# A change to a kernel

A Trainium2 kernel in raw Bass. Each change is traced through the code before it is run; then its result is given, and at the end why.

## The inputs

From the reference program:

~~~python
kernel_name = 'mk_macaron_d2_jaxref_r8_fcd4b0'
~~~

The reference program's inputs, by name, type and shape:

~~~text
L0_attn_x: float32 [16, 256, 128]
L0_attn_Wq: float32 [256, 128]
L0_attn_bq: float32 [256]
L0_attn_Wk: float32 [256, 128]
L0_attn_bk: float32 [256]
L0_attn_Wv: float32 [128, 128]
L0_attn_bv: float32 [128]
L0_attn_Wo: float32 [128, 128]
L0_attn_bo: float32 [128]
L0_attn_head_norm_w: float32 [16, 8]
L0_attn_lq1: float32 [16, 8]
L0_attn_lk1: float32 [16, 8]
L0_attn_lq2: float32 [16, 8]
L0_attn_lk2: float32 [16, 8]
L0_ffn_router_w: float32 [8, 128]
L0_ffn_experts_bias: float32 [8]
L0_ffn_w1: float32 [8, 128, 256]
L0_ffn_w3: float32 [8, 128, 256]
L0_ffn_w2: float32 [8, 256, 128]
L0_ffn_sw1: float32 [1, 128, 256]
L0_ffn_sw3: float32 [1, 128, 256]
L0_ffn_sw2: float32 [1, 256, 128]
L1_attn_q_w: float32 [128, 128]
L1_attn_k_w: float32 [128, 128]
L1_attn_v_w: float32 [128, 128]
L1_attn_o_w: float32 [128, 128]
L1_attn_cs_w1: float32 [32, 128]
L1_attn_cs_b1: float32 [32]
L1_attn_cs_w2: float32 [16, 32]
L1_attn_cs_b2: float32 [16]
L1_attn_decay_params: float32 [16, 8]
L1_ffn_ln_gamma: float32 [128]
L1_ffn_ln_beta: float32 [128]
L1_ffn_fc1_q: int32 [128, 512]
L1_ffn_fc1_scales: float32 [1, 512]
L1_ffn_fc1_bias: float32 [512]
L1_ffn_fc2_q: int32 [512, 128]
L1_ffn_fc2_scales: float32 [4, 128]
L1_ffn_fc2_bias: float32 [128]
~~~

## The kernel

This version passes the check below. Parts that the changes do not touch are left out, as marked.

~~~python
from contextlib import ExitStack
import numpy as np
import concourse.bass as bass
from concourse import mybir
F32 = mybir.dt.float32
F32R = mybir.dt.float32r
F16 = mybir.dt.float16
BF16 = mybir.dt.bfloat16
I32 = mybir.dt.int32
ALU = mybir.AluOpType
ACT = mybir.ActivationFunctionType
AX = mybir.AxisListType
P = 128
TG = 4
GN = TG * P
# ... lines 16 to 18 left out
SLOT = 256
# ... lines 20 to 28 left out
        self.engine, self.sem, self.n = engine, sem, 0
# ... lines 30 to 42 left out
    def sem(self, name):
        sem = self.nc.alloc_semaphore(f"{self.prefix}_{name}")
        self.sems.append(sem)
        return sem
# ... lines 47 to 50 left out
def wait_apart(engine, sem, value, made):
    if not isinstance(value, int):
        value = engine.compute_val(value)
        engine.wait_ge(made, 1)
    engine.wait_ge(sem, value)
class Steps:
    def __init__(self, engine, sem, per_round):
        self.engine, self.sem, self.per_round = engine, sem, per_round
    def begin(self, g):
        self.g, self.k = g, 0
    def __call__(self, instruction, apart=None):
# ... lines 62 to 70 left out
class ExpertWeights:
    def __init__(self, nc, ctx, w, tiles):
        self.w = w
        D, E = w["router_T"].shape
        NE, H = E + 1, w["w1"].shape[2]
        NC = H // P
        nm = Names(nc, ctx, "exp")
# ... lines 78 to 85 left out
        self.earlier = nm.sb("earlier", [P, P], F16)
# ... lines 87 to 100 left out
        self.before = nm.sb("before", [P, P], F32)
# ... lines 102 to 118 left out
def sorted_moe(nc, tag, x, ident, neghalf, made, ew, first_layer, fetched_here, x_in=None, later=None, deq=None, ahead=0, fetch=None, begin=None):
# ... lines 120 to 164 left out
    with ExitStack() as ctx:
        nm = Names(nc, ctx, tag)
# ... lines 167 to 247 left out
        xT_ready = nm.sem("xT_ready")
# ... lines 249 to 379 left out
        def _(a):
# ... lines 381 to 383 left out
            def normalise(g):
                a.wait_ge(shift_ready, g - ahead + 1)
                if g - ahead >= 2:
                    a.wait_ge(xn_lo, g - 1)
                for t in range(TG):
                    n = g * TG + t
                    last = nc.scalar.activation(xn[:, g % 2, t], x[:, n], ACT.Identity, bias=shift[:, n:n + 1], scale=rstd[:, n:n + 1])
                last.then_inc(xn_ready, 1)
# ... lines 392 to 407 left out
            def shared_high(g):
                for c in range(NC):
# ... lines 410 to 413 left out
                    nc.scalar.activation(h_hi[:, n % HR], h[:, c], ACT.Copy).then_inc(s_hi, 1)
# ... lines 415 to 419 left out
            def item_high(i):
# ... lines 421 to 423 left out
                nc.scalar.activation(h_hi[:, i % HR], h[:, i % 2], ACT.Copy).then_inc(hi_ready, 1)
            def keep_y(s):
# ... lines 426 to 429 left out
                nc.scalar.activation(y_sb[:, s % YR].rearrange("p j d -> p (j d)"), o_ps[:, i % 2, 0:J * P], ACT.Copy).then_inc(y_ready, 1)
            order = [E] + list(range(E)) if first_layer else []
            if begin:
                a.wait_ge(made, 1)
# ... lines 434 to 471 left out
        def _(dve):
# ... lines 473 to 560 left out
            def split_down(part):
                dve.wait_ge(down_in, 32)
                step(nc.vector.tensor_copy(ew.down_hi[:, part], down[:, part]))
                nc.vector.tensor_tensor(ew.down_lo[:, part], down[:, part], ew.down_hi[:, part], ALU.subtract).then_inc(down_split, 1)
# ... lines 565 to 594 left out
            def dequantize():
                q1, q2, s1, s2, cols = later.q1, later.q2, later.s1, later.s2, later.cols
# ... lines 597 to 599 left out
                nc.vector.tensor_scalar(w1g[:], w1[:], cols[:, 0:1], None, ALU.mult).then_inc(deq_own, 1)
# ... lines 601 to 606 left out
                nc.vector.tensor_tensor(deq.bias1[:], b_ps[:, 0:deq.NC], cols[:, 2:2 + deq.NC], ALU.add).then_inc(bias1_ready, 1)
# ... lines 608 to 757 left out
        def _(pe):
            def transpose_x(g):
                pe.wait_ge(xn_lo, g - ahead + 1)
                if g - ahead >= 2:
                    pe.wait_ge(xT_ready, g - 1)
# ... lines 763 to 767 left out
            def router_product(g):
                pe.wait_ge(xT_ready, g - ahead + 1)
                if g > ahead:
                    pe.wait_ge(rows_ready, sum(end <= g for _, end in BATCHES))
                for t in range(TG):
                    cols = slice(t * P, (t + 1) * P)
# ... lines 774 to 790 left out
            def shared_up(g):
                for c in range(NC):
                    n = g * NC + c
                    for which, ps, done in ((0, g_ps, s_g), (1, u_ps, s_u)):
                        if n >= 2:
                            pe.wait_ge(s_act if which == 0 else s_h, n - 1)
                        cols = slice(c * P, (c + 1) * P)
# ... lines 798 to 800 left out
            def shared_down(g):
# ... lines 802 to 804 left out
                for t in range(TG):
                    n = 0
                    cols = slice(t * P, (t + 1) * P)
# ... lines 808 to 859 left out
            def half_down(k):
# ... lines 861 to 863 left out
                for j in range(J):
                    n = 0
                    for c in range(NC):
                        cols = slice(c * SLOT + j * P, c * SLOT + (j + 1) * P)
# ... lines 868 to 872 left out
            def expert_down(s):
# ... lines 874 to 877 left out
                for j in range(J):
                    n = 0
                    for c in range(NC):
                        cols = slice(c * SLOT + j * P, c * SLOT + (j + 1) * P)
# ... lines 882 to 955 left out
        nm = Names(nc, ctx, "fetched")
# ... lines 957 to 960 left out
class DiffWeights:
    def __init__(self, nc, ctx, w):
        self.w = w
        nm = Names(nc, ctx, "later")
        D, QKV = w["wqkv"].shape
        HD = w["rope_cos"].shape[2]
# ... lines 967 to 988 left out
class LastWeights:
# ... lines 990 to 992 left out
        NF, (D, CS) = w["wv_f"].shape[0], w["cs_w1T"].shape
        nm = Names(nc, ctx, "last")
# ... lines 995 to 998 left out
        self.cols = nm.sb("cols", [P, 2 + F // P], F32)
# ... lines 1000 to 1008 left out
    def load(self, sp):
# ... lines 1010 to 1014 left out
        sp.dma_start(self.cols[:], w["ffn1_cols"]).then_inc(self.ffn_in, 16)
# ... lines 1016 to 1027 left out
        nm = Names(nc, ctx, "deq")
# ... lines 1029 to 1039 left out
        nm = Names(nc, ctx, "next")
# ... lines 1041 to 1051 left out
def quantized_ffn(nc, tag, x, ident, neghalf, made, w, out_tiles=None, stored=None, ew=None, fetch=None, following=None):
    NC = w.NC
    NG = x.shape[1] // TG - 1
    with ExitStack() as ctx:
        nm = Names(nc, ctx, tag)
# ... lines 1057 to 1139 left out
        def _(a):
            def high(g):
# ... lines 1142 to 1144 left out
                nc.scalar.activation(hT_hi[:, g % 2], t_ps[:], ACT.Copy).then_inc(hT_hi_ready, 1)
# ... lines 1146 to 1150 left out
            def keep_x(g):
                a.wait_ge(keep_ready, g + 1)
                a.wait_ge(hn_ready, g + 1)
                for t in range(TG):
                    xt = x[:, g * TG + t]
# ... lines 1156 to 1167 left out
        def _(dve):
# ... lines 1169 to 1201 left out
            def normalise(g):
                dve.wait_ge(r01_ready, g + 1)
                if g >= 1:
                    dve.wait_ge(hT_in_psum, g)
                for t in range(TG):
                    last = nc.vector.tensor_scalar(hn[:, t], x[:, g * TG + t], mv[:, g % 2, t, 0:1], r01[:, g % 2, t:t + 1],
                                                   ALU.subtract, ALU.mult)
                last.then_inc(hn_ready, 1)
# ... lines 1210 to 1277 left out
        def _(pe):
# ... lines 1279 to 1294 left out
            def down(g):
# ... lines 1296 to 1301 left out
                for t in range(TG):
                    cols = slice(t * P, (t + 1) * P)
# ... lines 1304 to 1316 left out
def diff_attention(nc, tag, x, ident, neghalf, made, later, ew, routed):
    HEADS, HD = 16, 8
    MAPS = 2 * HEADS
    CH = MAPS // 4
    S = 2 * P
# ... lines 1322 to 1327 left out
    QKV = 3 * MAPS * HD - MAPS * HD // 2
    QK = MAPS * HD
    PARTS = ((0, QK), (QK, QKV))
    LO = 32
    SCALE = HD ** -0.5
    PACK = 32
    USED = 3 * HD + 1
    LATE = P - USED + 1
# ... lines 1336 to 1341 stand in the diff
        nm = Names(nc, ctx, tag)
        qkv_bias, wo_bias, head_w, lam_in = later.qkv_bias, later.wo_bias, later.head_w, later.lam_in
        rope_cos, rope_sin = later.rope_cos, later.rope_sin
        wqkv_hi = nm.sb("wqkv_hi", [P, QKV], F16)
        wqkv_lo = nm.sb("wqkv_lo", [P, QKV], F16)
# ... lines 1347 to 1358 left out
        xT_hi = nm.sb("xT_hi", [P, S], F16)
        xT_lo = nm.sb("xT_lo", [P, S], F16)
        two_ones = nm.sb("two_ones", [P, P], F16)
        wo_rows = nm.sb("wo_rows", [P, P], F16)
        v_new = nm.sb("v_new", [P, 2, HEADS, HD], F32)
        v = nm.sb("v", [P, 2, 2, HEADS, PACK], F32)
        by_cos = nm.sb("by_cos", [P, 2, 2 * MAPS, HD], F32)
        by_sin = nm.sb("by_sin", [P, 2 * MAPS, HD], F32)
        rot = by_cos
# ... lines 1368 to 1388 left out
        on = osq
        onT = nm.sb("onT", [P, S], F32)
# ... lines 1391 to 1393 left out
        m_ps = nm.ps("m_ps", [P, 2, 512], F32)
# ... lines 1395 to 1397 left out
        if routed:
# ... lines 1399 to 1416 left out
            r_ps = m_ps[:, 1, 0:TG * E].rearrange("p (t e) -> p t e", e=E)
            c_ps = m_ps[:, 1, 0:(TG + 1) * E].rearrange("p (t e) -> p t e", e=E)
# ... lines 1419 to 1422 left out
        prepared = nm.sem("prepared")
# ... lines 1424 to 1431 left out
        rstd_ready = nm.sem("rstd_ready")
        xn_ready = nm.sem("xn_ready")
# ... lines 1434 to 1440 stand in the diff
        pack_hi = nm.sem("pack_hi")
        pack_lo = nm.sem("pack_lo")
# ... lines 1443 to 1449 left out
        peakT_ready = nm.sem("peakT_ready")
# ... lines 1451 to 1460 left out
        o_weighted = nm.sem("o_weighted")
# ... lines 1462 to 1468 left out
        onT_ready = nm.sem("onT_ready")
# ... lines 1470 to 1473 left out
        n_xn_ready = nm.sem("n_xn_ready")
# ... lines 1475 to 1502 left out
        def below(b, n):
            return isinstance(b, int) and b < n
# ... lines 1505 to 1510 left out
        def _(sp):
# ... lines 1512 to 1516 left out
            def spread_triangles(b):
                wait_apart(sp, packT_ready, b * 4 + 4, made)
# ... lines 1519 to 1525 left out
            def peaks(b, i):
                first, n, cols = ((0, CH, slice(P, S)), (0, CH // 2, slice(0, P)), (CH // 2, CH // 2, slice(0, P)))[i]
                sp.wait_ge(peakT_ready, b * 3 + i + 1)
                if i == 1:
                    sp.wait_ge(tri_ready, (b + 1) * 128)
                for c in range(n):
                    sp.dma_start(qT[USED - 1::PACK, b % 3, first + c, cols], peakT[i][4 * c:4 * c + 4]).then_inc(peaks_in[i], 16)
# ... lines 1533 to 1541 left out
            def keys(A, B, C, D, par):
# ... lines 1543 to 1546 left out
                for half in range(2):
# ... lines 1548 to 1550 left out
                    wait_apart(sp, packT_ready, A * 4 + (4 if half else 1), made)
                    if C is not None:
                        wait_apart(sp, st_ready, C * STEPS + HALF * (half + 1), made)
# ... lines 1554 to 1570 left out
        def _(pool):
# ... lines 1572 to 1594 left out
            def keep_v(b, par):
                new = v_new[:].rearrange("p j h d -> p (j h) d")
                to = v[:, par].rearrange("p j h w -> p (j h) w")
                nc.gpsimd.tensor_copy(to[:, :, HD + 1:2 * HD + 1], new)
                nc.gpsimd.tensor_tensor(v[:, par, :, :, 0:HD], v_new[:],
                                        branch[:].unsqueeze(1).unsqueeze(3).broadcast_to([P, 2, HEADS, HD]), ALU.mult).then_inc(v_ready, 1)
            scale_of(0)
            pool.wait_ge(packs_ready, 4)
            nc.gpsimd.memset(v[:, :, :, :, HD:HD + 1].rearrange("p a b c d -> p (a b c) d"), 1.0).then_inc(packs_ready, 1)
            nc.gpsimd.memset(k_pack[:, :, :, 3 * HD:3 * HD + 1].rearrange("p a b c -> p (a b) c"), 1.0).then_inc(packs_ready, 1)
# ... lines 1605 to 1609 left out
                nc.gpsimd.indirect_dma_start(
                    out=ew.xs, out_offset=bass.IndirectOffsetOnAxis(ap=ew.rows[:, k, g * TG + t:g * TG + t + 1], axis=0),
                    in_=ew.xh[:, g % 2, t], in_offset=None).then_inc(scattered[g % 2], 16)
# ... lines 1613 to 1625 stand in the diff
                        scatter(sends[0], sends[1] + SEND_AT[sends[2] - sends[1]].index(u))
                    if A is not None:
                        if u in (17, 18):
                            j = u - 17
                            wait_apart(pool, pack_hi, A * 4 + 3 + j, made)
                            nc.gpsimd.tensor_tensor(q_pack[:, j, :, HD:2 * HD], rot[:, j, 0:MAPS],
# ... lines 1632 to 1649 stand in the diff
                    if ew and A is not None and 1 <= A < NB - 1:
                        if u == WEIGH_AT:
                            weigh_fetched(A)
                        if u in ADD_AT:
# ... lines 1654 to 1656 left out
        def _(a):
# ... lines 1658 to 1660 left out
            nc.scalar.activation(v[:].rearrange("p a b c d -> p (a b c d)"), zeros(4 * HEADS * PACK), ACT.Copy, scale=0.0).then_inc(packs_ready, 1)
            def normalise(g, tiles):
                if tiles[0] == 0:
                    a.wait_ge(n_shift_ready, g + 1)
                    if g >= 1:
                        a.wait_ge(n_lo, g)
                for t in tiles:
                    last = nc.scalar.activation(n_xn[:, t], x[:, g * TG + t], ACT.Identity, bias=n_shift[:, t:t + 1], scale=n_rstd[:, t:t + 1])
                last.then_inc(n_xn_ready, 1)
# ... lines 1670 to 1674 left out
            def keep_peaks(b, i):
                n = MAPS if i == 0 else MAPS // 2
                a.wait_ge(peakT_in_psum, b * 3 + i + 1)
                if not below(b, 1):
                    a.wait_ge(peaks_in[i], b * 4 * n)
                nc.scalar.activation(peakT[i], m16[1][0:n, 0:P], ACT.Copy).then_inc(peakT_ready, 1)
            def turn(A, B, C, D, par):
                norms, routes, places, sends = groups(D)
                for u in range(STEPS):
                    if B is not None and u == 17:
                        keep_peaks(B, 0)
                    if D is not None and u == 3:
                        a.wait_ge(pv_done, (D + 1) * PAIRS)
                        a.wait_ge(o_in_psum, D * 2 + 1)
                        nc.scalar.activation(oT[:, 0], ot_ps[:, 0], ACT.Copy).then_inc(oT_copied, 1)
                    if C is not None:
                        a.wait_ge(st_ready, C * STEPS + u + 1)
                        if not (below(C, 1) and u < RING):
# ... lines 1693 to 1696 left out
                        if u == 14:
                            a.wait_ge(pv_done, C * PAIRS + PAIRS // 2)
                            if not below(C, 1):
# ... lines 1700 to 1708 stand in the diff
                            nc.scalar.activation(ew.xh[:, norms % 2, :, 0:P], n_xn[:], ACT.Copy).then_inc(n_hi, 1)
                    g = routes if u == 3 and places is None else norms if u == 21 and norms == routed - 1 else None
                    if g is not None:
                        a.wait_ge(n_xT_in_psum, g + 1)
                        nc.scalar.activation(ew.xT[:, g].rearrange("p a n -> p (a n)"), m16[1], ACT.Copy).then_inc(n_xT_ready, 1)
                    if D is not None:
                        if u == 8:
# ... lines 1716 to 1722 stand in the diff
                            nc.scalar.activation(xT_hi[:], m_ps[:, 0, 0:S], ACT.Copy, bias=1.0).then_inc(xT_hi_ready, 1)
                        if u == 4 and below(A, 2):
                            nc.scalar.activation(k_one[:, par].rearrange("p r c s -> p (r c s)").bitcast(F32), zeros(2 * CH * S),
                                                 ACT.Copy, scale=0.0).then_inc(packs_ready, 1)
# ... lines 1727 to 1745 stand in the diff
                                    a.wait_ge(packs_ready, 6)
                                else:
                                    a.wait_ge(packT_in_psum, A * 4)
                            src = rot[:, j, MAPS:].unsqueeze(2).broadcast_to([P, MAPS, 2, HD])
                            dst = k_pack[:, j, :, 0:2 * HD].rearrange("p m (r d) -> p m r d", d=HD)
                            nc.scalar.activation(dst, src, ACT.Copy).then_inc(pack_hi, 1)
                        if u == 15:
                            a.wait_ge(packT_in_psum, A * 4 + 1)
                            if not below(A, 1):
# ... lines 1755 to 1757 left out
                            nc.scalar.activation(kT[:, 0:4], m16[0].rearrange("p (c q) -> p c q", q=S),
                                                 ACT.Copy).then_inc(packT_ready, 1)
                        if u in (20, 21):
                            j = u - 20
                            a.wait_ge(packT_in_psum, A * 4 + 2 + j)
                            nc.scalar.activation(qT[:, A % 3, :, j * P:(j + 1) * P], m16[1 - j].rearrange("p (c q) -> p c q", q=P),
                                                 ACT.Copy).then_inc(packT_ready, 1)
                    if B is not None and u == 22:
                        keep_peaks(B, 1)
                    if A is not None and u == 23:
                        a.wait_ge(packT_in_psum, A * 4 + 4)
                        nc.scalar.activation(kT[:, 4:8], m16[0].rearrange("p (c q) -> p c q", q=S),
                                             ACT.Copy).then_inc(packT_ready, 1)
            turns(a, turn)
        @block.vector
        def _(dve):
# ... lines 1774 to 1791 left out
            def fold_bias():
# ... lines 1793 to 1800 left out
                nc.vector.tensor_tensor(wqkv_lo[:], folded, wqkv_hi[:], ALU.subtract).then_inc(prepared, 1)
# ... lines 1802 to 1804 left out
            def prepare_packs():
# ... lines 1806 to 1809 left out
                nc.vector.tensor_copy(ident_h[:], ident[:]).then_inc(prepared, 1)
            def prepare_branch():
# ... lines 1812 to 1823 left out
                nc.vector.tensor_scalar(branch[:], branch[:], -LAMBDA_INIT, None, ALU.add).then_inc(prepared, 1)
# ... lines 1825 to 1830 left out
            def weigh(b, half):
# ... lines 1832 to 1834 left out
                d_step(nc.vector.reciprocal(inv[:], m_ps[:].rearrange("p j (m w) -> p j m w", w=PACK)[:, :, :, HD]))
                cols = m_ps[:].rearrange("p j (h w) -> p (j h) w", w=2 * PACK)[:, :, HD + 1:2 * PACK - HD - 1]
                om = cols.rearrange("p a (r c) -> p a r c", r=2)[:, :, :, 0:HD]
                nc.vector.tensor_tensor(weighted[:].rearrange("p j h r d -> p (j h) r d"), om,
                                        inv[:].rearrange("p j (h r) -> p (j h) r", r=2).unsqueeze(3).broadcast_to([P, HEADS, 2, HD]),
                                        ALU.mult).then_inc(o_weighted, 1)
            def combine(b, half):
                dve.wait_ge(o_weighted, b * 2 + half + 1)
                heads = slice(8 * half, 8 * half + 8)
# ... lines 1844 to 1848 left out
                nc.vector.tensor_scalar(ms[:, :, heads], ms[:, :, heads], 1.0 / HD, RMS_EPS, ALU.mult, ALU.add).then_inc(ms_ready, 1)
            def rotate(A, j):
                hf = HD // 2
                if not below(A, 1):
# ... lines 1853 to 1860 stand in the diff
                sin = by_sin[:].rearrange("p (b m) d -> p b m d", b=2)
                nc.vector.tensor_tensor(cos, qk, rope_cos[:, j].unsqueeze(1).unsqueeze(1).broadcast_to([P, 2, MAPS, HD]), ALU.mult)
                for lo, hi in ((0, hf), (hf, 0)):
                    last = nc.vector.tensor_tensor(sin[:, :, :, lo:lo + hf], qk[:, :, :, hi:hi + hf],
                                                   rope_sin[:, j, lo:lo + hf].unsqueeze(1).unsqueeze(1).broadcast_to([P, 2, MAPS, hf]), ALU.mult)
                last.then_inc(rope_taken, 1)
            own = Counted(dve, n_own)
            flat = "p t e -> p (t e)"
            def norm_part(g, u):
# ... lines 1870 to 1874 left out
                if u == 2:
                    own.settle()
                    for t in range(TG):
                        last = nc.vector.bn_aggr(n_mv[:, t], n_stats[:, t])
# ... lines 1879 to 1885 stand in the diff
                    dve.wait_ge(n_hi, g + 1)
                    nc.vector.tensor_copy(n_words[:, g % 2, :, 1], ew.pair_row[:, g * TG:(g + 1) * TG])
# ... lines 1888 to 1977 left out
            def turn(A, B, C, D, par):
                norms, routes, places, sends = groups(D)
                for u in range(STEPS):
# ... lines 1981 to 1986 left out
                    if norms is not None:
                        norm_part(norms, u)
# ... lines 1989 to 1994 left out
                    if u == 14 and C is not None:
                        dve.wait_ge(pv_done, C * PAIRS + PAIRS // 2)
                        if not below(C, 1):
# ... lines 1998 to 2004 stand in the diff
                                                    ALU.mult).then_inc(on_ready, 1)
                    if ew and A is not None:
                        if u == 20 and 1 <= A < NB - 1:
                            dve.wait_ge(fetch_added, A * 2)
                    if A is not None:
                        if u == 20:
                            statistics(A + 1)
                        if u == 0:
# ... lines 2013 to 2017 left out
                            if below(A, 1):
                                fold_bias()
                        if u == 3:
                            dve.wait_ge(xT_hi_ready, A + 1)
                            nc.vector.scalar_tensor_tensor(xT_lo[:], m_ps[:, 0, 0:S], 1.0, xT_hi[:],
                                                           ALU.add, ALU.subtract).then_inc(xT_ready, 1)
                            if below(A, 1):
# ... lines 2025 to 2034 stand in the diff
                    if D is not None:
                        if u == 6:
# ... lines 2037 to 2039 left out
                        if u == 16:
                            dve.wait_ge(y_in_psum, D + 1)
                            xs = x[:, bass.ds(D * 2, 2)]
                            nc.vector.tensor_tensor(xs, xs, m_ps[:, 1, 0:S].rearrange("p (j d) -> p j d", d=P),
# ... lines 2044 to 2051 left out
        def _(pe):
            def scores(B, u, par):
                if below(B, 1) and u == 0:
                    pe.wait_ge(prepared, 3)
                if not (below(B, 1) and u < 2):
# ... lines 2057 to 2099 left out
            def values(b, pair, par):
                u = 2 * pair
                pe.wait_ge(prob_ready, b * STEPS + u + 2)
                if u == 0:
                    pe.wait_ge(v_ready, b + 1)
                    if not below(b, 1):
# ... lines 2106 to 2109 left out
                for part in ((1,) if key else (1, 0)):
                    for w in (u, u + 1):
                        _, m0, n = unit(w)
                        pr = prob[:, w % RING].rearrange("p (m q) -> p m q", m=n)
                        for i in range(n):
                            c, r = divmod((m0 + i) % 16, 4)
                            col = (c % 2) * S + part * P
                            src = pr[:, i, 0:P] if key else pr[:, i, part * P:(part + 1) * P]
                            last = nc.tensor.matmul(ot_ps[32 * r:32 * r + 32, c // 2, col:col + P],
                                                    v[:, par, key, (m0 + i) // 2], src,
                                                    start=bool(key) and c % 2 == 0, stop=not key, skip_group_check=True)
                last.then_inc(pv_done, 1)
# ... lines 2122 to 2128 stand in the diff
                pe.wait_ge(n_lo, g + 1)
                for part in range(2):
                    for t in range(TG):
                        c0 = part * GN + t * P
                        last = nc.tensor.transpose(m16[1][:, c0:c0 + P], ew.xh[:, g % 2, t, part * P:(part + 1) * P], ident_h[:])
                last.then_inc(n_xT_in_psum, 1)
            def router_product(g):
                pe.wait_ge(n_xT_ready, g + 1)
                for t in range(TG):
                    cols = slice(t * P, (t + 1) * P)
                    for i, (part, w) in enumerate(((0, ew.router_hi), (0, ew.router_lo), (1, ew.router_hi))):
                        last = nc.tensor.matmul(r_ps[:, t], ew.xT[:, g, part, cols], w[:], start=(i == 0), stop=(i == 2))
# ... lines 2141 to 2147 left out
                                            start=False, stop=(d == TG), skip_group_check=True)
                last.then_inc(ranks_in_psum, 1)
# ... lines 2150 to 2155 stand in the diff
                    if A is not None and B is None and u in FILL:
                        keep_busy(FILL[u])
# ... lines 2158 to 2167 left out
                    if u == 0 and C is not None:
                        pe.wait_ge(max_ready, (C + 1) * STEPS)
                        pe.wait_ge(peakT_ready, C * 3 + 2)
                        nc.tensor.transpose(m16[1][0:MAPS // 2, 0:P], peak[:, MAPS + MAPS // 2:], ident_h[:]).then_inc(peakT_in_psum, 1)
                    if u == 1 and A is not None:
                        pe.wait_ge(xn_ready, A + 1)
                        if not below(A, 1):
                            pe.wait_ge(packT_ready, A * 4)
                        for j in range(2):
                            last = nc.tensor.transpose(m_ps[:, 0, j * P:(j + 1) * P], xn[:, j], ident[:])
                        last.then_inc(xT_in_psum, 1)
                    if u == 2 and routes is not None and places is None:
                        pe.wait_ge(peakT_ready, C * 3 + 3)
                        transpose_x(routes)
                    if u == 2 and places is not None and routes is None:
                        pe.wait_ge(peakT_ready, C * 3 + 3)
                        ranks(places)
                    if norms is not None and norms == routed - 1:
                        if u == 20:
                            pe.wait_ge(o_weighted, C * 2 + 1)
                            transpose_x(norms)
                        if u == 22:
                            router_product(norms)
                    if u == 17 and B is not None:
                        if D is not None:
# ... lines 2193 to 2199 stand in the diff
                        b, half = (D, 1) if u == 5 else (C, 0)
                        pe.wait_ge(oT_copied, (b * 2 + half + 1) * 2)
                        if u == 5:
                            if A is not None:
                                pe.wait_ge(xT_ready, A + 1)
                            if C is not None:
                                pe.wait_ge(peakT_ready, C * 3 + 3)
# ... lines 2207 to 2212 left out
                            pe.wait_ge(o_weighted, D * 2 + 1)
                        else:
                            if D is not None:
                                pe.wait_ge(onT_ready, D + 1)
# ... lines 2217 to 2223 stand in the diff
                            if j and u == 17 and B is not None:
                                pe.wait_ge(peakT_ready, B * 3 + 1)
                            for c in range(4):
# ... lines 2227 to 2256 stand in the diff
                        if places is None:
                            router_product(routes)
                        else:
                            ranks(routes)
                    if u == 15 and D is not None:
                        pe.wait_ge(onT_ready, D + 1)
                        if routes is not None:
                            pe.wait_ge(logits_taken, routes + 1)
# ... lines 2265 to 2284 stand in the diff
                            for j in range(2):
                                last = nc.tensor.transpose(m16[0][:, c * S + j * P:c * S + (j + 1) * P],
                                                           k_pack[:, j, 4 * (h4 + c):4 * (h4 + c) + 4].rearrange("p m e -> p (m e)"), ident_h[:])
                        last.then_inc(packT_in_psum, 1)
                    if A is not None and u in (19, 20):
                        j = u - 19
                        pe.wait_ge(pack_lo_q, A * 2 + j + 1)
                        if B is not None:
                            pe.wait_ge(peakT_ready, B * 3 + 1)
                        if C is not None:
                            pe.wait_ge(o_weighted, C * 2 + 1)
# ... lines 2296 to 2301 left out
                    if B is not None and u == 21:
# ... lines 2303 to 2305 left out
                        elif C is not None:
                            pe.wait_ge(o_weighted, C * 2 + 1)
# ... lines 2308 to 2310 left out
            for n, (lo, hi) in enumerate(PARTS):
                last = nc.tensor.matmul(ot_ps[:, n, 0:hi - lo], o[:, 0].rearrange("p h d -> p (h d)"), later.wqkv[:, lo:hi], start=True, stop=True)
            last.then_inc(means_in_psum, 1)
            turns(pe, turn)
def linear_attention(nc, tag, x, ident, neghalf, made, later, norm):
# ... lines 2316 to 2318 left out
    S = 2 * P
# ... lines 2320 to 2324 left out
    with ExitStack() as ctx:
        nm = Names(nc, ctx, tag)
# ... lines 2327 to 2336 left out
        xT_hi = nm.sb("xT_hi", [P, 2, GN], F16)
        xT_lo = nm.sb("xT_lo", [P, 2, GN], F16)
# ... lines 2339 to 2352 left out
        prepared = nm.sem("prepared")
# ... lines 2354 to 2360 left out
        xT_ready = nm.sem("xT_ready")
# ... lines 2362 to 2411 left out
        def _(a):
            a.wait_ge(later.lin_in, later.LIN_LOADS)
            nc.scalar.activation(tbase[:], rows[:, 1:2], ACT.Tanh, scale=0.5).then_inc(base_ready, 1)
            def normalise(g, b):
                a.wait_ge(norm.shift_ready, g + 1)
                if not early(g, 1):
                    a.wait_ge(xT_in_psum, g)
                for t in range(TG):
                    last = nc.scalar.activation(xn[:, t], x[:, g * TG + t], ACT.Identity,
                                                bias=norm.shift[:, g * TG + t:g * TG + t + 1], scale=norm.rstd[:, g * TG + t:g * TG + t + 1])
                last.then_inc(xn_ready, 1)
            def high(g, b):
                a.wait_ge(xT_in_psum, g + 1)
                nc.scalar.activation(xT_hi[:, b], tkq_ps[:], ACT.Copy).then_inc(xT_hi_ready, 1)
# ... lines 2426 to 2437 left out
            def copy_kq(g, b, which):
                a.wait_ge(kq_in_psum, g * 2 + which + 1)
                nc.scalar.activation((kT, qT)[which][:, b], tkq_ps[:], ACT.Copy).then_inc(kq_ready, 1)
            def copy_v(g, f):
# ... lines 2442 to 2444 left out
                nc.scalar.activation(v_sb[:, (f // 2) % 2], v_ps[:, 1], ACT.Copy).then_inc(v_copied, 1)
            normalise(0, 0)
            a.wait_ge(prepared, 1)
# ... lines 2448 to 2471 left out
        def _(dve):
# ... lines 2473 to 2494 left out
            def low(g, b):
                dve.wait_ge(xT_hi_ready, g + 1)
                nc.vector.tensor_tensor(xT_lo[:, b], tkq_ps[:], xT_hi[:, b], ALU.subtract).then_inc(xT_ready, 1)
# ... lines 2498 to 2513 left out
            nc.vector.tensor_scalar(half_b2[:], rows[:, 0:1], 0.5, None, ALU.mult).then_inc(prepared, 1)
# ... lines 2515 to 2561 left out
        def _(pe):
# ... lines 2563 to 2573 left out
            def hidden(g, b):
                pe.wait_ge(xT_ready, g + 1)
# ... lines 2576 to 2578 left out
            def project(g, b, which):
                if which == 1:
                    pe.wait_ge(kq_ready, g * 2 + 1)
                three(tkq_ps[:], w_hi[:, which], w_lo[:, which], b).then_inc(kq_in_psum, 1)
# ... lines 2583 to 2598 left out
            pe.wait_ge(prepared, 1)
# ... lines 2600 to 2622 left out
class Begin:
    def __init__(self, x, x_tiles, x_in, ident, ident_in, neghalf, made, experts):
        self.x, self.x_tiles, self.x_in = x, x_tiles, x_in
        self.ident, self.ident_in, self.neghalf, self.made = ident, ident_in, neghalf, made
        self.experts = experts
    def load(self, sp):
        n = self.x_tiles.shape[1] // len(self.x_in)
        for q, arrived in enumerate(self.x_in):
            tiles = slice(q * n, (q + 1) * n)
            sp.dma_start(self.x[:, tiles], self.x_tiles[:, tiles]).then_inc(arrived, 16)
            if q == 0:
                sp.dma_start(self.ident[:], self.ident_in).then_inc(self.experts.consts_in, 16)
                self.experts.load_consts(sp)
    def clear(self, dve):
        T = self.x_tiles.shape[1]
        dve.memset(self.neghalf[:], -0.5)
        dve.memset(self.x[:, T:], 0.0).then_inc(self.made, 1)
def build(nc, phases, x_d, const, ins, out_d):
    T = x_d.shape[0] * x_d.shape[1] // P
    NG = T // TG
    with ExitStack() as ctx:
        nm = Names(nc, ctx, "all")
        x = nm.sb("x", [P, T + TG, P], F32)
        ident = nm.sb("ident", [P, P], F32)
        neghalf = nm.sb("neghalf", [P, 64], F32)
        stored = nm.sem("stored")
        made = nm.sem("made")
# ... lines 2650 to 2654 left out
        begin = Begin(x, x_tiles, x_in, ident, const["ident"], neghalf, made, experts)
        if "a" not in phases:
            with nc.Block() as block:
# ... lines 2658 to 2665 left out
                def _(dve):
                    begin.clear(dve)
                    dve.wait_ge(made, 1)
# ... lines 2669 to 2674 left out
        last = LastWeights(nc, ctx, ins)
# ... lines 2676 to 2765 left out
~~~

## The check

Each version is built for the chip and then run in the instruction-level simulator with its race detector on. The run must end, and the outputs must be finite and agree with the reference within bounds. A version can fail by a data race, a semaphore race, a deadlock, NaN or inf, wrong values, a read of memory that it has not written, or a refusal by the build. The simulator fills memory that was never written with NaN and refuses most reads of bytes that still belong to an earlier tile. The race detector takes semaphore waits and drains, with what follows from them, as order. Queue order serves between TensorE's matmuls and transposes, except in the row-tile case below; on another engine it does not order a compute instruction's write after an earlier compute instruction's read, whatever the distance. It also counts as data races, when nothing orders them, two engines on one PSUM bank and 32-partition quadrant, reads included; two matmuls from different row tiles of one tiling mode into one bank and quadrant; and two Pool instructions in which different Q7 cores both read or both write the same 16 partitions, the cores being counted from each operand's start partition. A wait on an engine's compute instruction covers its earlier compute instructions. Most reads of SBUF or PSUM bytes last written under another tensor's name are refused, padding included.

## Change 1, to the kernel above

~~~diff
--- before.py
+++ after.py
@@ -1336,6 +1336,7 @@
     RMS_EPS = 1e-6
     FILL = {1: 5, 3: 5, 8: 8, 12: 8, 14: 9, 17: 4}
     WEIGH_AT = 1
+    NORMALISE_AT = {8: (0,), 9: (1, 2), 11: (3,)}
     ADD_AT = (3, 6)
     SEND_AT = {4: (16, 18, 20, 22), 8: (10, 13, 16, 18, 19, 20, 22, 23)}
     with ExitStack() as ctx:
@@ -1434,7 +1435,8 @@
         xT_in_psum = nm.sem("xT_in_psum")
         xT_hi_ready = nm.sem("xT_hi_ready")
         xT_ready = nm.sem("xT_ready")
-        qkv_in_psum = nm.sem("qkv_in_psum")
+        qk_in_psum = nm.sem("qk_in_psum")
+        v_in_psum = nm.sem("v_in_psum")
         rope_taken = nm.sem("rope_taken")
         v_taken = nm.sem("v_taken")
         rot_ready = nm.sem("rot_ready")
@@ -1613,13 +1615,19 @@
             def turn(A, B, C, D, par):
                 norms, routes, places, sends = groups(D)
                 for u in range(STEPS):
+                    if A is not None and u in (9, 11):
+                        j = (u - 9) // 2
+                        pool.wait_ge(rope_taken, A * 2 + j + 1)
+                        if not below(A, 1):
+                            pool.wait_ge(pack_lo, A * 2)
+                        nc.gpsimd.tensor_tensor(rot[:, j], by_cos[:, j], by_sin[:], ALU.add).then_inc(rot_ready, 1)
                     if C is not None:
                         key, m0, n = unit(u)
                         wait_apart(pool, exp_ready, C * STEPS + u + 1, made)
                         pr = prob[:, u % RING].rearrange("p (m q) -> p m q", m=n)[:, :, 0:P]
                         nc.gpsimd.affine_select(out=pr, in_=pr, compare_op=ALU.is_ge, fill=0.0, base=0,
                                                 pattern=[[0, n], [1, P]], channel_multiplier=-1).then_inc(prob_ready, 1)
-                    if norms is not None and u == 6:
+                    if norms is not None and u == 5:
                         pool.wait_ge(n_var_ready, norms + 1)
                         nc.gpsimd.tensor_tensor(n_rstd[:], n_var[:], neghalf[:, 0:TG], ALU.pow).then_inc(n_rstd_ready, 1)
                     if sends and u in SEND_AT[sends[2] - sends[1]]:
@@ -1632,18 +1640,12 @@
                                                     q_pack[:, j, :, 0:HD], ALU.subtract).then_inc(pack_lo_q, 1)
                         if u == 21:
                             scale_of(A + 1)
-                        if u in (9, 12):
-                            j = (u - 9) // 3
-                            pool.wait_ge(rope_taken, A * 2 + j + 1)
-                            if not below(A, 1):
-                                pool.wait_ge(pack_lo, A * 2)
-                            nc.gpsimd.tensor_tensor(rot[:, j], by_cos[:, j], by_sin[:], ALU.add).then_inc(rot_ready, 1)
                     if B is not None and u == 4:
                         if D is not None:
                             wait_apart(pool, pv_done, (D + 1) * PAIRS, made)
                         if below(B, 1):
                             pool.wait_ge(prepared, 3)
-                        wait_apart(pool, v_taken, B * 2 + 2, made)
+                        wait_apart(pool, v_taken, B + 1, made)
                         keep_v(B, 1 - par)
                     if D is not None and u == 8:
                         rms_of(D)
@@ -1700,9 +1702,9 @@
                                 a.wait_ge(o_in_psum, C * 2)
                             nc.scalar.activation(oT[:, 0], ot_ps[:, 0], ACT.Copy).then_inc(oT_copied, 1)
                     if norms is not None:
-                        if u in (10, 11):
-                            normalise(norms, (0, 1) if u == 10 else (2, 3))
-                        if u == 16:
+                        if u in NORMALISE_AT:
+                            normalise(norms, NORMALISE_AT[u])
+                        if u == 13:
                             a.wait_ge(n_xn_ready, 2 * norms + 2)
                             if norms >= 2:
                                 a.wait_ge(scattered[norms % 2], norms // 2 * 2 * TG * 16)
@@ -1716,7 +1718,7 @@
                             guess_rms(D)
                         if u == 13:
                             a.wait_ge(onT_in_psum, D + 1)
-                            nc.scalar.activation(onT[:], m_ps[:, 0, 0:S], ACT.Copy).then_inc(onT_ready, 1)
+                            nc.scalar.activation(onT[:], m_ps[:, 1, S:2 * S], ACT.Copy).then_inc(onT_ready, 1)
                     if A is not None:
                         if u == 2:
                             a.wait_ge(xT_in_psum, A + 1)
@@ -1727,19 +1729,18 @@
                         if u == 5 and below(A, 1):
                             a.wait_ge(lam_summed, 1)
                             nc.scalar.activation(lam_exp[:], lam_sum[:], ACT.Exp).then_inc(lam_exped, 1)
-                        if u in (9, 12):
-                            j = (u - 9) // 3
-                            a.wait_ge(rope_taken, A * 2 + j + 1)
+                        if u == 11:
+                            a.wait_ge(v_in_psum, A + 1)
                             if B is not None:
                                 a.wait_ge(v_ready, B + 1)
-                            nc.scalar.activation(v_new[:, j].rearrange("p h d -> p (h d)"), m_ps[:, 1, QK:QKV - QK], ACT.Copy).then_inc(v_taken, 1)
+                            nc.scalar.activation(v_new[:].rearrange("p j h d -> p (j h d)"), m_ps[:, 0, 0:S], ACT.Copy).then_inc(v_taken, 1)
                         if u in (16, 17):
                             j = u - 16
                             src = rot[:, j, 0:MAPS].unsqueeze(2).broadcast_to([P, MAPS, 2, HD])
                             dst = q_pack[:, j].rearrange("p m (r d) -> p m r d", d=2 * HD)[:, :, :, 0:HD]
                             nc.scalar.activation(dst, src, ACT.Copy).then_inc(pack_hi, 1)
-                        if u in (12, 13):
-                            j = u - 12
+                        if u in (10, 12):
+                            j = (u - 10) // 2
                             a.wait_ge(rot_ready, A * 2 + j + 1)
                             if j == 0:
                                 if below(A, 1):
@@ -1853,8 +1854,8 @@
                     dve.wait_ge(pack_hi, A * 4)
                     dve.wait_ge(pack_lo, A * 2)
                     dve.wait_ge(pack_lo_q, A * 2)
-                dve.wait_ge(qkv_in_psum, A * 2 + j + 1)
-                qk = m_ps[:, :, 0:QK].rearrange("p b (m d) -> p b m d", d=HD)
+                dve.wait_ge(qk_in_psum, A * 2 + j + 1)
+                qk = m_ps[:, :, j * QK:(j + 1) * QK].rearrange("p b (m d) -> p b m d", d=HD)
                 if j:
                     dve.wait_ge(rot_ready, A * 2 + 1)
                 cos = by_cos[:, j].rearrange("p (b m) d -> p b m d", b=2)
@@ -1879,7 +1880,7 @@
                     own.mark(last)
                     own.settle()
                     nc.vector.tensor_scalar(n_var[:], n_mv[:, :, 1], LN_EPS, None, ALU.add).then_inc(n_var_ready, 1)
-                if u == 9:
+                if u == 7:
                     dve.wait_ge(n_rstd_ready, g + 1)
                     nc.vector.scalar_tensor_tensor(n_shift[:], n_mv[:, :, 0], -1.0, n_rstd[:], ALU.mult, ALU.mult).then_inc(n_shift_ready, 1)
                 if u == 17:
@@ -1998,7 +1999,7 @@
                             dve.wait_ge(o_in_psum, C * 2)
                         nc.vector.tensor_copy(oT[:, 1], ot_ps[:, 1]).then_inc(oT_copied, 1)
                     if D is not None:
-                        if u == 10:
+                        if u == 11:
                             dve.wait_ge(rms_ready, D + 1)
                             nc.vector.tensor_tensor(on[:].rearrange("p j h d -> p (j h) d"), o[:].rearrange("p j h d -> p (j h) d"),
                                                     rms[:].rearrange("p j h -> p (j h)").unsqueeze(2).broadcast_to([P, 2 * HEADS, HD]),
@@ -2025,10 +2026,10 @@
                                 prepare_packs()
                         if u == 16 and below(A, 1):
                             prepare_branch()
-                        if u in (8, 11):
-                            rotate(A, (u - 8) // 3)
-                        if u in (13, 14):
-                            j = u - 13
+                        if u in (8, 10):
+                            rotate(A, (u - 8) // 2)
+                        if u in (11, 13):
+                            j = (u - 11) // 2
                             dve.wait_ge(pack_hi, A * 4 + 1 + j)
                             nc.vector.tensor_tensor(k_pack[:, j, :, 2 * HD:3 * HD], rot[:, j, MAPS:],
                                                     k_pack[:, j, :, 0:HD], ALU.subtract).then_inc(pack_lo, 1)
@@ -2122,7 +2123,7 @@
             def bank_free(A, D):
                 if A is not None:
                     pe.wait_ge(rope_taken, A * 2 + 2)
-                    pe.wait_ge(v_taken, A * 2 + 2)
+                    pe.wait_ge(v_taken, A + 1)
                 else:
                     pe.wait_ge(o_weighted, D * 2 + 2)
             def transpose_x(g):
@@ -2150,6 +2151,10 @@
             def keep_busy(n):
                 for i in range(n if ew else 0):
                     nc.tensor.matmul(st_ps[:, i % 2], ew.ident_h[:], ew.up_hi[:, 0].rearrange("p a h -> p (a h)"), start=True, stop=True)
+            def project(out, j, cols):
+                for i, (xt, wt) in enumerate(((xT_hi, wqkv_hi), (xT_hi, wqkv_lo), (xT_lo, wqkv_hi))):
+                    last = nc.tensor.matmul(out, xt[:, j * P:(j + 1) * P], wt[:, cols], start=(i == 0), stop=(i == 2))
+                return last
             def turn(A, B, C, D, par):
                 norms, routes, places, sends = groups(D)
                 for u in range(STEPS):
@@ -2193,7 +2198,7 @@
                             pe.wait_ge(x_added, D + 1)
                         elif A is not None:
                             pe.wait_ge(rope_taken, A * 2 + 2)
-                            pe.wait_ge(v_taken, A * 2 + 2)
+                            pe.wait_ge(v_taken, A + 1)
                         pe.wait_ge(max_ready, B * STEPS + 16)
                         nc.tensor.transpose(m16[1][0:MAPS, 0:P], peak[:, 0:MAPS], ident_h[:]).then_inc(peakT_in_psum, 1)
                     if (u == 5 and D is not None) or (u == 17 and C is not None):
@@ -2217,7 +2222,7 @@
                                 pe.wait_ge(x_added, D + 1)
                             elif A is not None:
                                 pe.wait_ge(rope_taken, A * 2 + 2)
-                                pe.wait_ge(v_taken, A * 2 + 2)
+                                pe.wait_ge(v_taken, A + 1)
                             if A is not None:
                                 pe.wait_ge(packT_ready, A * 4 + 1)
                         for j in range(2):
@@ -2227,30 +2232,30 @@
                                 last = nc.tensor.transpose(m_ps[:, j, c * P:(c + 1) * P],
                                                            oT[:, c // 2, (c % 2) * S + j * P:(c % 2) * S + (j + 1) * P], ident[:])
                         last.then_inc(o_in_psum, 1)
-                    if u in (7, 10) and A is not None:
-                        j = (u - 7) // 3
-                        pe.wait_ge(xT_ready, A + 1)
-                        if below(A, 1):
-                            pe.wait_ge(prepared, 1)
-                        if j == 1:
-                            pe.wait_ge(rope_taken, A * 2 + 1)
-                            pe.wait_ge(v_taken, A * 2 + 1)
-                        else:
+                    if u in (7, 8) and A is not None:
+                        j = u - 7
+                        if j == 0:
+                            pe.wait_ge(xT_ready, A + 1)
+                            if below(A, 1):
+                                pe.wait_ge(prepared, 1)
                             if C is not None:
                                 pe.wait_ge(peakT_ready, C * 3 + 3)
                             if D is not None:
                                 pe.wait_ge(o_weighted, D * 2 + 2)
-                        for part, (lo, hi) in enumerate(PARTS):
-                            out = m_ps[:, part, 0:hi - lo]
-                            for i, (xt, wt) in enumerate(((xT_hi, wqkv_hi), (xT_hi, wqkv_lo), (xT_lo, wqkv_hi))):
-                                last = nc.tensor.matmul(out, xt[:, j * P:(j + 1) * P], wt[:, lo:hi], start=(i == 0), stop=(i == 2))
-                        last.then_inc(qkv_in_psum, 1)
+                        for part in range(2):
+                            last = project(m_ps[:, part, j * QK:(j + 1) * QK], j, slice(part * QK, (part + 1) * QK))
+                        last.then_inc(qk_in_psum, 1)
+                    if u == 10 and A is not None:
+                        pe.wait_ge(rope_taken, A * 2 + 1)
+                        for j in range(2):
+                            last = project(m_ps[:, 0, j * P:(j + 1) * P], j, slice(2 * QK, QKV))
+                        last.then_inc(v_in_psum, 1)
                     if u == 13 and D is not None:
                         pe.wait_ge(on_ready, D + 1)
                         if A is not None:
                             pe.wait_ge(rope_taken, A * 2 + 2)
                         for j in range(2):
-                            last = nc.tensor.transpose(m_ps[:, 0, j * P:(j + 1) * P], on[:, j].rearrange("p h d -> p (h d)"), ident[:])
+                            last = nc.tensor.transpose(m_ps[:, 1, S + j * P:S + (j + 1) * P], on[:, j].rearrange("p h d -> p (h d)"), ident[:])
                         last.then_inc(onT_in_psum, 1)
                     if routes is not None and u == 13:
                         bank_free(A, D)
@@ -2265,20 +2270,19 @@
                             if places is not None:
                                 pe.wait_ge(ranks_taken, routes + 1)
                         if A is not None:
-                            pe.wait_ge(v_taken, A * 2 + 2)
+                            pe.wait_ge(rope_taken, A * 2 + 2)
                         for j in range(2):
                             out = m_ps[:, 1, j * P:(j + 1) * P]
                             nc.tensor.matmul(out, two_ones[:], wo_rows[:], start=True, stop=False)
                             last = nc.tensor.matmul(out, onT[:, j * P:(j + 1) * P], wo[:], start=False, stop=True)
                         last.then_inc(y_in_psum, 1)
-                    if A is not None and u in (15, 22):
-                        h4 = 0 if u == 15 else 4
-                        if u == 15:
+                    if A is not None and u in (14, 22):
+                        h4 = 0 if u == 14 else 4
+                        if u == 14:
                             pe.wait_ge(pack_lo, A * 2 + 2)
+                            pe.wait_ge(v_taken, A + 1)
                             if below(A, 1):
                                 pe.wait_ge(prepared, 2)
-                            if D is not None:
-                                pe.wait_ge(onT_ready, D + 1)
                         else:
                             pe.wait_ge(packT_ready, A * 4 + 3)
                         for c in range(4):
~~~

### Trace

1. The diff, hunk by hunk.
- `NORMALISE_AT` added; ACT's `normalise` moves from u = 10, 11 to u = 8, 9, 11.
- `qkv_in_psum` is split into `qk_in_psum` and `v_in_psum`.
- Pool: `rot` adds move from u = 9, 12 to the head of u = 9, 11; the `n_rstd` pow moves from u = 6 to 5; the `v_taken` wait becomes `B + 1`.
- ACT: the `xh` high copy moves from u = 16 to 13. `onT` is read from `m_ps[:, 1, S:2 * S]`. `v_new` is copied once, at u = 11, from `m_ps[:, 0, 0:S]`. The k pack copies move to u = 10, 12.
- DVE: `rotate` reads columns `j * QK:(j + 1) * QK` of both `m_ps` halves, at u = 8, 10. `n_shift` moves to u = 7, `on` to u = 11, `pack_lo` to u = 11, 13.
- PE: `bank_free` and two other waits become `v_taken >= A + 1`. `project` is added. q/k products run at u = 7, 8, v products at u = 10. `onT` transposes go to bank 1. The y wait becomes `rope_taken`, and the first k transposes move to u = 14 with a `v_taken` wait in place of `onT_ready`.

2. Shapes. HEADS = 16, HD = 8, MAPS = 32, so QK = 256, QKV = 768 - 128 = 640, S = 256. `m_ps` is `[P, 2, 512]` F32: each half is 512 * 4 = 2048 bytes, one PSUM bank. Bank 0 takes q for j = 0 at columns 0:256 and j = 1 at 256:512; bank 1 takes k likewise. v is `slice(512, 640)`, 128 columns per j, into bank 0 at 0:128 and 128:256. `v_new[P, 2, 16, 8]` flattens to 256 columns, matching the ACT read. All matmul outputs stay in one bank and are legal. Bounds and shapes close.

3. Counts. `qk_in_psum` rises by 2 per turn and DVE waits for 2A+1 and 2A+2. `v_in_psum` rises by 1, waited at A+1. `v_taken` rises by 1; the printed waits are A+1 and B+1. `rope_taken` still rises by 2. These agree.

4. Do q/k products for j = 1 wait for DVE to leave the banks? In the first turn A = 0 with B, C and D all None. PE at u = 7: `xT_ready >= 1`, `prepared >= 1`, then three matmuls into bank 0 columns 0:256, three into bank 1 columns 0:256, and `qk_in_psum` becomes 1. PE at u = 8, j = 1: every wait stands under `if j == 0:`, so none is met. `FILL[8]` adds `keep_busy` matmuls into `st_ps`, with no wait printed. Then come three matmuls into bank 0 columns 256:512 and three into bank 1.

5. DVE at u = 8 runs `rotate(0, 0)`: `dve.wait_ge(qk_in_psum, A * 2 + j + 1)` is a wait for 1. It then reads `qk = m_ps[:, :, 0:256]`, in both banks, through `cos` and the two `sin` multiplies, and only the last one increments `rope_taken`. The wait for 1 covers PE's j = 0 work only. PE's j = 1 writes are later on PE's queue, and `rotate(0, 0)` does not wait for `qk_in_psum >= 2`.

6. Does anything else order the two? For PE after DVE, the removed lines were `if j == 1:` with `pe.wait_ge(rope_taken, A * 2 + 1)`; nothing replaces them in the block. For DVE after PE, `rotate(0, 0)` would need a wait on a later PE increment, and none is printed before it. The columns are disjoint, yet the bank and all four quadrants are the same. The Trainium skill's PSUM page says a TensorE write and a VectorE read in one bank and quadrant collide even at different addresses or disjoint columns, and that bank × quadrant is what must be guarded. The check counts it as a data race. The suspicion stands: PE writing j = 1 is unordered with DVE reading j = 0, in both banks.

7. v at u = 10: `pe.wait_ge(rope_taken, A * 2 + 1)` is a wait for 1 at A = 0. It covers `rotate(0, 0)` but not `rotate(0, 1)`, which reads bank 0 columns 256:512 after `qk_in_psum >= 2` and `rot_ready >= 1`. The v matmuls write bank 0 columns 0:256 meanwhile. Neither side waits for the other: the DVE does not take `v_in_psum`, and PE does not wait for `rope_taken >= 2` there. This is a second bank conflict.

8. ACT's `v_new` copy reads bank 0 after `v_in_psum >= A + 1`. It has no wait on `rope_taken >= 2A + 2`, so its read can also meet `rotate(A, 1)` in bank 0. Reads against reads count. The removed copy had waited for `rope_taken`; this one relies on PE, whose wait was for 2A+1 only.

9. `onT` in bank 1: PE transposes at u = 13 wait for `rope_taken >= 2A + 2`, which clears both rotates. With `routes` present, `router_product` or `ranks` follows on PE in the same u, into `r_ps` or `c_ps`, also bank 1. `bank_free` waits for `rope_taken` and `v_taken`, not `onT_ready`. ACT's copy of `m_ps[:, 1, S:2 * S]` waits for `onT_in_psum` only, so that write meets that read. This is a further conflict, in later turns.

10. y at u = 15 waits for `onT_ready >= D + 1` and `rope_taken`; bank 1 is then clear of ACT's onT read. The first k transposes into `m16[0]` at u = 14 wait for `v_taken >= A + 1`. How `m16` is placed is in lines left out, so nothing is concluded there.

11. Is there a wait cycle? DVE `rotate(A, 0)` needs PE u = 7. Pool's add at u = 9 needs that rotate. DVE `rotate(A, 1)` at u = 10 needs that add. ACT's k copy at u = 10 needs the add, DVE `pack_lo` at u = 11 needs that copy. Pool's u = 11 add needs `rotate(A, 1)`, ACT u = 12 needs that add, DVE u = 13 needs ACT u = 12, PE u = 14 needs DVE u = 13. ACT u = 11 needs PE u = 10, which needs `rotate(A, 0)`. The chain runs forward in u with no return, so no cycle appears in it.

12. The norm chain: pow at Pool u = 5, `n_shift` at DVE u = 7, `normalise` at ACT u = 8, 9, 11, high copy at u = 13 after `2 * norms + 2`. Three increments per group are now made (u = 8, 9, 11) where there had been two: at norms = 0 the wait for 2 is met after tiles 0 to 2, before tile 3's activation is known complete. The copy reads all of `n_xn`, so a same-engine read of tile 3 is unordered by that wait. This is a later possible race too.

13. Weighing. The conflict of steps 4 to 6 comes first, in the first attention turn, with no wait on either side and PE going on into the same banks just as DVE is released. Those of steps 7, 8, 9 and 12 follow. All are data races; no build refusal or deadlock precedes them in the printed code. The forecast is a data race on the `m_ps` banks.

Verdict before the run: it fails with a data race (chance of passing: 3 in 100).

### Result

The version failed with a data race.

~~~text
PsumBankConflict: PSUM bank conflict (core 0): DVE READ(diff_m_ps) and the earlier PE WRITE(diff_m_ps) both use PSUM bank 6, partitions 0-31, and nothing orders them: the earlier instruction is PE instruction #1608 and engine DVE is only synchronized with PE instructions through #1597.
Prior Instruction I-13260 :  PE Matmult out=[dt.float32@diff_m_ps_set+256:[[1024, 128], [1, 256]]] in=[dt.float16@diff_wqkv_hi_set:[[640, 128], [1, 256]], dt.float16@diff_xT_lo_set+128:[[256, 128], [1, 128]]] start_tensor_calc=False stop_tensor_calc=True tile_size=(128, 128) tile_position=(0, 0) 
Current Instruction I-11042 : DVE TensorTensor wait:S[diff_qk_in_psum]>=1 out=[dt.float32@diff_by_cos_set:[[1024, 128], [1, 512]]] in=[dt.float32@diff_m_ps_set:[[1024, 128], [512, 2], [1, 256]], dt.float32@later_rope_cos_set:[[16, 128], [0, 2], [0, 32], [1, 8]]] op=AluOpType.mult 
~~~

## Trying a fix

Steps 4 to 6 found it: `I-13260`, PE #1608, writes token half j = 1 at offset 256 of bank 6, while DVE's `qk_in_psum >= 1` orders it only through #1597. The first rotation must wait for both halves; steps 7, 8, 9 and 12 need mending too.

~~~diff
--- before.py
+++ after.py
@@ -1706,5 +1706,5 @@
                             normalise(norms, NORMALISE_AT[u])
                         if u == 13:
-                            a.wait_ge(n_xn_ready, 2 * norms + 2)
+                            a.wait_ge(n_xn_ready, 3 * norms + 3)
                             if norms >= 2:
                                 a.wait_ge(scattered[norms % 2], norms // 2 * 2 * TG * 16)
@@ -1855,5 +1855,5 @@
                     dve.wait_ge(pack_lo, A * 2)
                     dve.wait_ge(pack_lo_q, A * 2)
-                dve.wait_ge(qk_in_psum, A * 2 + j + 1)
+                dve.wait_ge(qk_in_psum, A * 2 + 2)
                 qk = m_ps[:, :, j * QK:(j + 1) * QK].rearrange("p b (m d) -> p b m d", d=HD)
                 if j:
@@ -2246,6 +2246,6 @@
                             last = project(m_ps[:, part, j * QK:(j + 1) * QK], j, slice(part * QK, (part + 1) * QK))
                         last.then_inc(qk_in_psum, 1)
-                    if u == 10 and A is not None:
-                        pe.wait_ge(rope_taken, A * 2 + 1)
+                    if u == 11 and A is not None:
+                        pe.wait_ge(rope_taken, A * 2 + 2)
                         for j in range(2):
                             last = project(m_ps[:, 0, j * P:(j + 1) * P], j, slice(2 * QK, QKV))
@@ -2260,4 +2260,6 @@
                     if routes is not None and u == 13:
                         bank_free(A, D)
+                        if D is not None:
+                            pe.wait_ge(onT_ready, D + 1)
                         if places is None:
                             router_product(routes)
~~~

Both q/k halves now precede either rotation, and both rotations precede the v products, whose semaphore carries that order to ACT. Routing writes follow ACT's `onT` read, and `xh` waits for all three increments per group. The new waits point forward: PE u = 11 needs DVE u = 10, and ACT u = 11 needs PE u = 11. The risk is a cycle or another bank conflict through left-out score or routing lines. Chance of passing: 80 in 100.

The patched version passed the check.

The pass confirms that the patch cures the reported conflict; the patched version was not run on a chip. The first rotation no longer overlaps the `j = 1` products, the v products move to u = 11 behind both rotations, and routing waits for ACT's `onT` copy. No run tested the hunks for v, routing and `n_xn_ready` alone, so the need for each rests on the code. The forecast's risk of a cycle was a guess at left-out lines.

## Why change 1 failed

The deciding rule is in the task's check and in the Trainium skill's PSUM page: two engines in one bank and quadrant collide even at disjoint columns. Before the change, the wait for `rope_taken` under `if j == 1:` kept PE out of both banks until DVE had read them. On a chip, accesses that overlap would raise status 1004 and mostly return wrong data to the reader (not run).

The trace in hindsight. The forecast before the first run was right, and steps 4 to 6 decided it. Step 4's empty B, C and D rest on turn lines left out.

The failing run stopped at the first conflict and left the doubts of steps 7, 8, 9 and 12 untested. The patched version has none of them: v waits for `rope_taken, A * 2 + 2`, which also orders ACT's v copy after both rotates; routing waits for `onT_ready`; the `n_xn_ready` wait becomes `3 * norms + 3`, which is 3 at norms = 0 instead of 2. Its pass shows that they hold together, not that each fault would have been reported.

To carry over. When a change packs two products into different columns of one PSUM bank on the same 32-partition quadrants, has another engine read the first, and drops the wait between them, check that the reader of the first waits for the second product's write too, or that the second write waits for that read.
